# A change to a kernel

A Trainium2 kernel in raw Bass. Each change is traced through the code before it is run; then its result is given, and at the end why.

## The kernel

This version passes the check below.

~~~python
import numpy as np
import concourse.bass as bass
import concourse.mybir as mybir
F32 = mybir.dt.float32
I32 = mybir.dt.int32
ALU = mybir.AluOpType
ACT = mybir.ActivationFunctionType
BATCH, FIELDS, EMBED, DENSE = 1024, 32, 64, 16
HID1, HID2 = 512, 256
P = 128
HALVES = 2
ROWS = BATCH // HALVES
BLOCKS = BATCH // P
GROUPS = FIELDS // 2
FOURS = FIELDS // 4
TILES = FIELDS * (FIELDS - 1) // 4
SLOTS = TILES // 2
FC = (2 * TILES + DENSE) // P
CHUNK_TILES = P // 2
N1, N2 = HID1 // P, HID2 // P
K_LOAD = 8
K_AHEAD = 3
KP_RING = 3
PROD_RING = 12
LAG = 4
RAW_RING = 16
REST = 192
WIDTH = 256
STAGES = (1, 1, 1, 1)
LAST = len(STAGES) - 1
STAGES_PER_HALF = ROWS // WIDTH
BATCH_UNITS = (5, 6, 5)
MIX0_ODD, GROUP_AT, MIX0_EVEN, MIX1_AT, MIX1_RING = 0, 1, 2 * GROUPS + 1, 2 * GROUPS + 2, 4
PLACES = MIX1_AT + MIX1_RING
def mixed_fields(m, i):
    if m % 2 == 0:
        return (4 * m, 4 * m + 3) if i == 0 else (4 * m + 1, 4 * m + 3)
    return (4 * m + 2, 4 * m + 1) if i == 0 else (4 * m + 2, 4 * m)
def slot_order():
    order = []
    for k in range(2, GROUPS):
        for a in range(2 * (k // 2)):
            order.append(((2 * a, (k, None)), (2 * a + 1, (k, None))))
        if k >= 5 and (k % 4 == 1 or k == GROUPS - 1):
            m = 2 * ((k - 5) // 4) if k < GROUPS - 1 else FOURS - 2
            order.append(((4 * m, (2 * m + 1, None)), (4 * m + 1, (0, m))))
            order.append(((4 * m + 4, (0, m + 1)), (4 * m + 5, (2 * m + 3, None))))
            if m % 4 == 2:
                order.append(((4 * m - 6, (1, m - 2)), (4 * m - 1, (1, m - 1))))
                order.append(((4 * m + 2, (1, m)), (4 * m + 7, (1, m + 1))))
    return order
SLOT = slot_order()
assert len(SLOT) == SLOTS
assert all(a[0] % 2 == 0 and b[0] % 2 == 1 for a, b in SLOT)
def partners(tile):
    factor, m = tile[1]
    return (2 * factor, 2 * factor + 1) if m is None else mixed_fields(m, factor)
TILE = [tile for slot in SLOT for tile in slot]
assert len({frozenset((tile[0], f)) for tile in TILE for f in partners(tile)}) == 2 * TILES
def group_place(st, k):
    return GROUP_AT + GROUPS * (st % 2) + k
def mixed_place(i, m):
    if i == 0:
        return MIX0_ODD if m % 2 else MIX0_EVEN
    return MIX1_AT + m % MIX1_RING
def factor_place(st, tile):
    factor, m = tile[1]
    return group_place(st, factor) if m is None else mixed_place(factor, m)
def groups_of(tile):
    owner, (factor, m) = tile
    return [owner // 2, factor] if m is None else [owner // 2, 2 * m, 2 * m + 1]
LOOKUP = (0, 2, 4)
SMALL = 1000
SMALL_P, SMALL_C = 125, 8
HOT_UNITS = 2 * SMALL_C * WIDTH // (2 * ROWS)
UNIT_SLOTS = ROWS // WIDTH
UNIT = [(st, s) for st in range(len(STAGES)) for s in range(0, SLOTS, UNIT_SLOTS)]
UNITS = len(UNIT)
CHUNK_UNITS = CHUNK_TILES // (2 * UNIT_SLOTS)
def unit_slots(u):
    return range(UNIT[u][1], UNIT[u][1] + UNIT_SLOTS)
def unit_at(st, s):
    return (st * SLOTS + s) // UNIT_SLOTS
def batches():
    out = []
    for st in range(len(STAGES)):
        for c in range(0, SLOTS // UNIT_SLOTS, CHUNK_UNITS):
            first, end = c, min(c + CHUNK_UNITS, SLOTS // UNIT_SLOTS)
            for n in BATCH_UNITS:
                out.append((st, unit_at(st, 0) + first, min(n, end - first)))
                first += out[-1][2]
            assert first == end
    return out
BATCHES = batches()
BATCH_OF = [b for b, (st, u, n) in enumerate(BATCHES) for i in range(n)]
def batch_tiles(b):
    st, first, n = BATCHES[b]
    return [(2 * s + q, u, i, q) for u in range(first, first + n) for i, s in enumerate(unit_slots(u))
            for q in range(2)]
def summed_behind(b):
    st, first, n = BATCHES[b + 1]
    return first + min(LAG, n) - 1
def chunk_end(st, c):
    t = min((c + 1) * CHUNK_TILES, TILES) - 1
    return BATCH_OF[unit_at(st, t // 2)]
def mix_unit(st, m):
    k = min(2 * m + 2, GROUPS - 1)
    return unit_at(st, next(s for s in range(SLOTS) if SLOT[s][0][1] == (k, None))) + 2
def mixed_free(st, m):
    places = [mixed_place(i, m) for i in range(2)]
    before = [u for u in range(mix_unit(st, m)) for s in unit_slots(u) for tile in SLOT[s]
              if tile[1][1] is not None and mixed_place(*tile[1]) in places]
    return max(before) + 1 if before else 0
def gather_order():
    gathers, events = [], []
    for st, n in enumerate(STAGES):
        for k in range(0, GROUPS, n):
            first = len(gathers)
            if st or k not in LOOKUP:
                gathers += [(g, st) for g in range(k, k + n)]
            events.append((st, k, n, range(first, len(gathers))))
    return gathers, events
GATHER, EVENT = gather_order()
EVENT_OF = [e for e, (st, k, n, raws) in enumerate(EVENT) for r in raws]
def lookup_of(e):
    st, k, n, raws = EVENT[e]
    return LOOKUP.index(k) if st == 0 and k in LOOKUP else None
def group_event(st, k):
    return next(e for e, (s, first, n, raws) in enumerate(EVENT) if s == st and first <= k < first + n)
TRANSPOSE_AT = [0, 0, 0, 1, 2, 4, 7, 10, 13, 17, 23, 25, 31, 36, 41, 47, 52, 57, 61, 63, 64, 66, 69, 72, 75, 79, 85,
                87, 93, 98, 103, 109, 114, 119, 123, 125, 126, 128, 131, 134, 137, 141, 147, 149, 155, 160, 165,
                171, 176, 181, 185, 187, 188, 190, 193, 196, 199, 203, 209, 211, 217, 222, 227, 233]
assert len(TRANSPOSE_AT) == len(EVENT)
assert all(TRANSPOSE_AT[group_event(UNIT[u][0], g)] <= u
           for u in range(UNITS) for s in unit_slots(u) for tile in SLOT[s] for g in groups_of(tile))
def events_at(u):
    return [e for e in range(len(EVENT)) if TRANSPOSE_AT[e] == u]
def fours_at(u):
    return [m for m in range(FOURS) if mix_unit(UNIT[u][0], m) == u]
def feature_place(t, n):
    c, i = divmod(t, CHUNK_TILES)
    return c, 32 * (i % 4) + 2 * (i // 4) + n
def dense_row(n):
    used = 2 * (TILES - (FC - 1) * CHUNK_TILES) // 4
    return 32 * (n // (32 - used)) + used + n % (32 - used)
def pairwise_tower(nc, dense, ids, hot_ids, row_no, tables, kd, ident_in, sel_in, w1, b1, w2, b2, w3, out):
    from contextlib import ExitStack
    ctx = ExitStack()
    with ctx:
        def sb(name, shape, dt=F32):
            return ctx.enter_context(nc.sbuf_tensor(name, shape, dt))
        def sem(name):
            return ctx.enter_context(nc.semaphore(name))
        ids_sb = sb("ids_sb", [P, BLOCKS, FIELDS], I32)
        raw = sb("raw", [P, RAW_RING, 2, 2, EMBED])
        pair = sb("pair", [P, PLACES, WIDTH])
        k_sb = sb("k_sb", [P, SLOTS, P])
        prod = sb("prod", [P, PROD_RING, 2, ROWS])
        z_sb = sb("z_sb", [P, FC, BATCH])
        w3_sb = sb("w3_sb", [P, N2, 32])
        hot_ids_sb = sb("hot_ids_sb", [P, len(LOOKUP), 2, WIDTH], I32)
        row_sb = sb("row_sb", [P, SMALL_C])
        b1_sb = sb("b1_sb", [P, N1])
        b2_sb = sb("b2_sb", [P, N2])
        ident = sb("ident", [P, P])
        ones_sel = sb("ones_sel", [P, 64])
        rest = sb("rest", [P, REST])
        T_SLOTS = len(LOOKUP) * 2 * SMALL_C * EMBED // P
        table_sb = k_sb[:, SLOTS - T_SLOTS:SLOTS, :].rearrange("p a n -> p (a n)").rearrange(
            "p (i n c e) -> p i n c e", i=len(LOOKUP), n=2, c=SMALL_C)
        def hot(i, n, c):
            at = (SMALL_C * n + c) * WIDTH
            return prod[0:SMALL_P, HOT_UNITS * i + at // (2 * ROWS), at // ROWS % 2, at % ROWS:at % ROWS + WIDTH]
        W_SLOTS = (FC * HID1 + N1 * HID2) // P
        w1_sb = k_sb[:, 0:FC * N1, :].rearrange("p (c a) n -> p c (a n)", c=FC)
        w2_sb = k_sb[:, FC * N1:W_SLOTS, :].rearrange("p (c a) n -> p c (a n)", c=N1)
        h1_sb = prod[:, 0:4, :, :].rearrange("p (h a) b n -> p h (a b) n", h=HALVES)
        h2_sb = prod[:, 4:6, :, :]
        y_sb = prod[:, 6, 0, :]
        kp = [ctx.enter_context(nc.psum_tensor(f"kp{i}", [P, 2, ROWS], F32)) for i in range(KP_RING)]
        z_ps = ctx.enter_context(nc.psum_tensor("z_ps", [P, WIDTH], F32))
        tr_ps = ctx.enter_context(nc.psum_tensor("tr_ps", [P, ROWS], F32))
        K_LOADS = [(j, min(j + K_LOAD, SLOTS)) for j in range(0, SLOTS, K_LOAD)]
        ids_in = sem("ids_in")
        consts_in = sem("consts_in")
        row_no_in = sem("row_no_in")
        hot_ids_in = [sem(f"hot_ids_in{i}") for i in range(len(LOOKUP))]
        table_in = [sem(f"table_in{i}") for i in range(len(LOOKUP))]
        hot_ready = sem("hot_ready")
        raw_in = [sem(f"raw_in{i}") for i in range(RAW_RING)]
        k_in = [sem(f"k_in{j}") for j in range(len(K_LOADS))]
        weights_in = sem("weights_in")
        dense_in = sem("dense_in")
        rested = sem("rested")
        transposed = sem("transposed")
        evacuated = sem("evacuated")
        mixed_copied = sem("mixed_copied")
        mixed_in = [sem(f"mixed_in{i}") for i in range(MIX1_RING)]
        kp_done = sem("kp_done")
        prod_done = sem("prod_done")
        reduced = sem("reduced")
        z_out = sem("z_out")
        z_last = sem("z_last")
        mlp_done = sem("mlp_done")
        mlp_out = sem("mlp_out")
        y_stored = sem("y_stored")
        MLP = [(1, h, n) for h in range(HALVES) for n in range(N1)]
        MLP += [(2, h, n) for h in range(HALVES) for n in range(N2)] + [(3, 0, 0)]
        def mlp_at(layer, h, n):
            return MLP.index((layer, h, n))
        def mixed_use(st, m):
            return st * (FOURS // MIX1_RING) + m // MIX1_RING
        block = ctx.enter_context(nc.Block())
        @block.sync
        def _(sp):
            def load_k(j):
                first, end = K_LOADS[j]
                sp.dma_start(k_sb[:, first:end, :], kd[:, first:end, :]).then_inc(k_in[j], 16)
            def mix_across(st, m):
                sp.wait_ge(evacuated, group_event(st, 2 * m) + 1)
                if mixed_free(st, m):
                    sp.wait_ge(prod_done, mixed_free(st, m))
                low, high = slice(0, 64), slice(64, 128)
                to, of = (low, high) if m % 2 == 0 else (high, low)
                sp.dma_start(pair[to, mixed_place(1, m), :], pair[of, group_place(st, 2 * m), :]).then_inc(mixed_in[m % MIX1_RING], 16)
            def load_hot_ids(i):
                sp.dma_start(hot_ids_sb[0:SMALL_P, i, :, :],
                             hot_ids[i:i + 1, :, :].broadcast_to([SMALL_P, 2, WIDTH])).then_inc(hot_ids_in[i], 16)
            def load_tables(i):
                for n in range(2):
                    table = tables[2 * LOOKUP[i] + n].rearrange("(p c) e -> p c e", c=SMALL_C)
                    sp.dma_start(table_sb[0:SMALL_P, i, n, :, :], table).then_inc(table_in[i], 16)
            load_hot_ids(0)
            sp.dma_start(row_sb[0:SMALL_P, :], row_no).then_inc(row_no_in, 16)
            load_tables(0)
            load_hot_ids(1)
            load_tables(1)
            load_k(0)
            load_hot_ids(2)
            load_tables(2)
            for j in range(1, K_AHEAD):
                load_k(j)
            for u in range(UNITS):
                st, s = UNIT[u]
                for m in fours_at(u):
                    mix_across(st, m)
                j = s // K_LOAD
                if st == 0 and s % K_LOAD == 0 and j + K_AHEAD < len(K_LOADS):
                    sp.wait_ge(kp_done, u + 1)
                    load_k(j + K_AHEAD)
                if st == LAST and s == W_SLOTS:
                    sp.wait_ge(kp_done, u)
                    sp.dma_start(w1_sb, w1).then_inc(weights_in, 16)
                    sp.dma_start(w2_sb, w2).then_inc(weights_in, 16)
                    sp.dma_start(w3_sb[:, :, :], w3).then_inc(weights_in, 16)
                    sp.dma_start(b1_sb[:, :], b1).then_inc(weights_in, 16)
                    sp.dma_start(b2_sb[:, :], b2).then_inc(weights_in, 16)
        @block.gpsimd
        def _(pool):
            pool.wait_ge(ids_in, 16)
            for r, (g, b) in enumerate(GATHER):
                if r >= RAW_RING and EVENT_OF[r - RAW_RING] != (EVENT_OF[r - RAW_RING - 1] if r > RAW_RING else None):
                    pool.wait_ge(transposed, EVENT_OF[r - RAW_RING] + 1)
                for i in range(2):
                    for n in range(2):
                        f = 2 * g + n
                        nc.gpsimd.indirect_dma_start(
                            raw[:, r % RAW_RING, i, n, :], None, tables[f],
                            bass.IndirectOffsetOnAxis(ap=ids_sb[:, 2 * b + i, f:f + 1], axis=0),
                        ).then_inc(raw_in[r % RAW_RING], 16)
                        nc.gpsimd.memset(rest[:, :], 0.0).then_inc(rested, 1)
                        pool.wait_ge(rested, 4 * r + 2 * i + n + 1)
        @block.scalar
        def _(act):
            act.dma_start(ids_sb[:, :, :], ids).then_inc(ids_in, 16)
            act.dma_start(ident[:, :], ident_in).then_inc(consts_in, 16)
            act.dma_start(ones_sel[:, :], sel_in).then_inc(consts_in, 16)
            act.dma_start(z_sb[:, FC - 1, :], dense).then_inc(dense_in, 16)
            def evacuate(e):
                st, k, n, raws = EVENT[e]
                if st >= 2 and k == 0:
                    act.wait_ge(prod_done, unit_at(st - 1, 0))
                act.wait_ge(transposed, e + 1)
                nc.scalar.activation(pair[:, group_place(st, k):group_place(st, k) + n, :],
                                     tr_ps[:, 0:n * WIDTH].rearrange("p (n w) -> p n w", n=n),
                                     ACT.Copy).then_inc(evacuated, 1)
            def mix_copies(st, m):
                act.wait_ge(evacuated, group_event(st, 2 * m + 1) + 1)
                if mixed_free(st, m):
                    act.wait_ge(prod_done, mixed_free(st, m))
                a, b = mixed_place(0, m), mixed_place(1, m)
                k = group_place(st, 2 * m)
                one, both = (slice(0, 64), slice(64, 128)) if m % 2 == 0 else (slice(64, 128), slice(0, 64))
                nc.scalar.activation(pair[one, a, :], pair[one, k, :], ACT.Copy).then_inc(mixed_copied, 1)
                nc.scalar.activation(pair[both, a:b + 1:b - a, :],
                                     pair[both, k + 1:k + 2, :].broadcast_to([64, 2, WIDTH]),
                                     ACT.Copy).then_inc(mixed_copied, 1)
            def features_out(st, c):
                act.wait_ge(reduced, chunk_end(st, c) + 1)
                nc.scalar.activation(z_sb[:, c, st * WIDTH:(st + 1) * WIDTH], z_ps[:, :], ACT.Copy).then_inc(z_out, 1)
            for u in range(UNITS):
                st, s = UNIT[u]
                for c in range(FC - 1):
                    if u == summed_behind(chunk_end(st, c)) + 1:
                        features_out(st, c)
                for e in events_at(u):
                    evacuate(e)
                for m in fours_at(u):
                    mix_copies(st, m)
            act.wait_ge(weights_in, 5 * 16)
            for i in range(len(MLP)):
                layer, h, n = MLP[i]
                src = kp[(UNITS + i) % KP_RING]
                act.wait_ge(mlp_done, i + 1)
                if i == 0:
                    act.wait_ge(reduced, len(BATCHES))
                if layer == 1:
                    nc.scalar.activation(h1_sb[:, h, n, :], src[:, 0, :], ACT.Relu,
                                         bias=b1_sb[:, n:n + 1]).then_inc(mlp_out, 1)
                elif layer == 2:
                    nc.scalar.activation(h2_sb[:, h, n, :], src[:, 0, :], ACT.Relu,
                                         bias=b2_sb[:, n:n + 1]).then_inc(mlp_out, 1)
                else:
                    nc.scalar.activation(y_sb[0:64, :], src[0:64, 0, :], ACT.Copy).then_inc(mlp_out, 1)
            act.wait_ge(mlp_out, len(MLP))
            act.dma_start(out, y_sb[0:64:32, :]).then_inc(y_stored, 16)
            act.wait_ge(y_stored, 16)
        @block.vector
        def _(dve):
            def add_dense(st):
                dve.wait_ge(reduced, chunk_end(st, FC - 1) + 1)
                dve.wait_ge(dense_in, 16)
                last = z_sb[:, FC - 1, st * WIDTH:(st + 1) * WIDTH]
                nc.vector.tensor_tensor(last, z_ps[:, :], last, ALU.add).then_inc(z_last, 1)
            def wait_factors(st, tiles):
                for owner, (k, m) in tiles:
                    if m is None:
                        dve.wait_ge(evacuated, group_event(st, k) + 1)
                    else:
                        dve.wait_ge(mixed_copied, 2 * (st * FOURS + m + 1))
                        if k == 1:
                            dve.wait_ge(mixed_in[m % MIX1_RING], 16 * (mixed_use(st, m) + 1))
            dve.wait_ge(row_no_in, 16)
            for i in range(len(LOOKUP)):
                dve.wait_ge(hot_ids_in[i], 16)
                for c in range(SMALL_C):
                    for n in range(2):
                        nc.vector.tensor_scalar(hot(i, n, c), hot_ids_sb[0:SMALL_P, i, n, :],
                                                row_sb[0:SMALL_P, c:c + 1], None,
                                                ALU.is_equal).then_inc(hot_ready, 1)
            for u in range(UNITS):
                st, s = UNIT[u]
                if u < PROD_RING and u % HOT_UNITS == 0:
                    dve.wait_ge(transposed, group_event(0, LOOKUP[u // HOT_UNITS]) + 1)
                if st and u == summed_behind(chunk_end(st - 1, FC - 1)) + 1:
                    add_dense(st - 1)
                if u >= PROD_RING and BATCH_OF[u - PROD_RING] != BATCH_OF[u - PROD_RING - 1]:
                    dve.wait_ge(reduced, BATCH_OF[u - PROD_RING] + 1)
                tiles = [tile for x in unit_slots(u) for tile in SLOT[x]]
                if len({factor_place(st, tile) for tile in tiles}) == 1:
                    wait_factors(st, tiles[:1])
                    place = factor_place(st, tiles[0])
                    dve.wait_ge(kp_done, u + 1)
                    nc.vector.tensor_tensor(
                        prod[:, u % PROD_RING, :, :].rearrange("p q (i n) -> p (q i) n", i=UNIT_SLOTS),
                        kp[u % KP_RING][:, :, :].rearrange("p q (i n) -> p (q i) n", i=UNIT_SLOTS),
                        pair[:, place:place + 1, :].broadcast_to([P, 2 * UNIT_SLOTS, WIDTH]),
                        ALU.mult).then_inc(prod_done, 1)
                else:
                    wait_factors(st, tiles)
                    dve.wait_ge(kp_done, u + 1)
                    for i in range(UNIT_SLOTS):
                        a, b = [factor_place(st, tile) for tile in tiles[2 * i:2 * i + 2]]
                        last = nc.vector.tensor_tensor(prod[:, u % PROD_RING, :, i * WIDTH:(i + 1) * WIDTH],
                                                       kp[u % KP_RING][:, :, i * WIDTH:(i + 1) * WIDTH],
                                                       pair[:, a:b + 1:b - a, :], ALU.mult)
                    last.then_inc(prod_done, 1)
            add_dense(LAST)
        @block.tensor
        def _(pe):
            pe.wait_ge(consts_in, 2 * 16)
            def transpose_event(e):
                st, k, n, raws = EVENT[e]
                if e:
                    pe.wait_ge(evacuated, e)
                lookup = lookup_of(e)
                if lookup is not None:
                    pe.wait_ge(table_in[lookup], 2 * 16)
                    for c in range(SMALL_C):
                        for i in range(2):
                            pe.wait_ge(hot_ready, 2 * (SMALL_C * lookup + c) + i + 1)
                            last = nc.tensor.matmul(tr_ps[64 * i:64 * i + 64, 0:WIDTH],
                                                    table_sb[0:SMALL_P, lookup, i, c, :], hot(lookup, i, c),
                                                    start=(c == 0), stop=(c == SMALL_C - 1), skip_group_check=True)
                for r in raws:
                    g, b = GATHER[r]
                    pe.wait_ge(raw_in[r % RAW_RING], (r // RAW_RING + 1) * 4 * 16)
                    for i in range(2):
                        to = (g - k) * WIDTH + i * P
                        last = nc.tensor.transpose(tr_ps[:, to:to + P],
                                                   raw[:, r % RAW_RING, i, :, :].rearrange("p a n -> p (a n)"),
                                                   ident[:, :])
                last.then_inc(transposed, 1)
            def products(u):
                st, s = UNIT[u]
                if u >= KP_RING:
                    pe.wait_ge(prod_done, u - KP_RING + 1)
                for i, x in enumerate(unit_slots(u)):
                    if st == 0 and x % K_LOAD == 0:
                        pe.wait_ge(k_in[x // K_LOAD], 16)
                    for q in range(2):
                        owner = SLOT[x][q][0]
                        rows = slice(64 * q, 64 * q + 64)
                        pe.wait_ge(evacuated, group_event(st, owner // 2) + 1)
                        last = nc.tensor.matmul(kp[u % KP_RING][:, q, i * WIDTH:(i + 1) * WIDTH], k_sb[rows, x, :],
                                                pair[rows, group_place(st, owner // 2), :],
                                                start=True, stop=True)
                last.then_inc(kp_done, 1)
            def reductions(b):
                st, first, n = BATCHES[b]
                tiles = batch_tiles(b)
                c = tiles[0][0] // CHUNK_TILES
                if tiles[0][0] == 0 and st:
                    pe.wait_ge(z_last, st)
                elif tiles[0][0] and tiles[0][0] % CHUNK_TILES == 0:
                    pe.wait_ge(z_out, st * (FC - 1) + c)
                pe.wait_ge(prod_done, first + n)
                for t, u, i, q in tiles:
                    g = t % 4
                    col = 2 * ((t % CHUNK_TILES) // 4)
                    last = nc.tensor.matmul(z_ps[32 * g:32 * g + 32, :], ones_sel[:, 30 - col:62 - col],
                                            prod[:, u % PROD_RING, q, i * WIDTH:(i + 1) * WIDTH],
                                            start=(t % CHUNK_TILES < 4),
                                            stop=(t % CHUNK_TILES >= CHUNK_TILES - 4 or t >= TILES - 4),
                                            skip_group_check=True)
                last.then_inc(reduced, 1)
            def mlp_step(i):
                layer, h, n = MLP[i]
                after = (h + 1) * STAGES_PER_HALF
                if i < KP_RING:
                    pe.wait_ge(prod_done, UNITS + i - KP_RING + 1)
                else:
                    pe.wait_ge(mlp_out, i - KP_RING + 1)
                dst = kp[(UNITS + i) % KP_RING]
                if layer == 1:
                    for c in range(FC):
                        if c < FC - 1:
                            pe.wait_ge(z_out, (after - 1) * (FC - 1) + c + 1)
                        else:
                            pe.wait_ge(z_last, after)
                        last = nc.tensor.matmul(dst[:, 0, :], w1_sb[:, c, n * P:(n + 1) * P],
                                                z_sb[:, c, h * ROWS:(h + 1) * ROWS],
                                                start=(c == 0), stop=(c == FC - 1))
                elif layer == 2:
                    for c in range(N1):
                        pe.wait_ge(mlp_out, mlp_at(1, h, c) + 1)
                        last = nc.tensor.matmul(dst[:, 0, :], w2_sb[:, c, n * P:(n + 1) * P], h1_sb[:, h, c, :],
                                                start=(c == 0), stop=(c == N1 - 1))
                else:
                    for c in range(N2):
                        for half in range(HALVES):
                            pe.wait_ge(mlp_out, mlp_at(2, half, c) + 1)
                            last = nc.tensor.matmul(dst[32 * half:32 * half + 32, 0, :], w3_sb[:, c, :],
                                                    h2_sb[:, half, c, :], start=(c == 0), stop=(c == N2 - 1),
                                                    skip_group_check=True)
                last.then_inc(mlp_done, 1)
            for u in range(UNITS):
                for e in events_at(u):
                    transpose_event(e)
                products(u)
                b = BATCH_OF[u]
                if b and u == summed_behind(b - 1):
                    reductions(b - 1)
            pe.wait_ge(weights_in, 5 * 16)
            mlp_step(0)
            reductions(len(BATCHES) - 1)
            for i in range(1, len(MLP)):
                mlp_step(i)
def kernel(**inputs):
    import numpy as _np
    import concourse.bacc as _bacc
    from concourse import mybir as _mybir
    from concourse.bass_utils import run_bass_kernel_spmd as _run
    tables = [_np.asarray(inputs[f"tbl_{f}"]) for f in range(FIELDS)]
    small = [f for f in range(FIELDS) if tables[f].shape[0] == SMALL][:2 * len(LOOKUP)]
    others = [f for f in range(FIELDS) if f not in small]
    field_at = [small.pop(0) if i // 2 in LOOKUP else others.pop(0) for i in range(FIELDS)]
    tables = [tables[f] for f in field_at]
    pair_no = {}
    for r in range(FIELDS):
        for c in range(r + 1, FIELDS):
            pair_no[(r, c)] = len(pair_no)
    pairs = len(pair_no)
    kin = _np.asarray(inputs["L0_rec_kernel"])
    k_order = _np.zeros((SLOTS, 2, 2), _np.int64)
    w1_rows = _np.zeros((FC, P), _np.int64)
    for s in range(SLOTS):
        for q in range(2):
            owner = SLOT[s][q][0]
            for n, partner in enumerate(partners(SLOT[s][q])):
                first, second = field_at[owner], field_at[partner]
                p = pair_no[(min(first, second), max(first, second))]
                k_order[s, owner % 2, n] = p if first < second else pairs + p
                w1_rows[feature_place(2 * s + q, n)] = p
    dense = _np.asarray(inputs["dense_ctx"])
    dense_rows = _np.zeros((P, BATCH), dense.dtype)
    for n in range(DENSE):
        w1_rows[FC - 1, dense_row(n)] = pairs + n
        dense_rows[dense_row(n)] = dense[:, n]
    kt = _np.concatenate([kin.transpose(2, 1, 0), kin], axis=1)
    kt = kt[:, k_order.reshape(-1), :].reshape(EMBED, SLOTS, 2, 2, EMBED)
    kd = kt.transpose(2, 0, 1, 3, 4).reshape(P, SLOTS, P)
    w1 = _np.asarray(inputs["W_top1"])[w1_rows.reshape(-1)].reshape(FC, P, HID1).transpose(1, 0, 2)
    w2 = _np.asarray(inputs["W_top2"]).reshape(N1, P, HID2).transpose(1, 0, 2)
    w3 = _np.zeros((P, N2, 32), _np.float32)
    w3[:, :, 0] = _np.asarray(inputs["W_top3"]).reshape(N2, P).transpose(1, 0)
    b1 = _np.asarray(inputs["b_top1"]).reshape(N1, P).transpose(1, 0)
    b2 = _np.asarray(inputs["b_top2"]).reshape(N2, P).transpose(1, 0)
    ids_in = _np.asarray(inputs["ids"])[:, field_at]
    ids = ids_in.reshape(BLOCKS, P, FIELDS).transpose(1, 0, 2)
    hot_ids = _np.stack([ids_in[0:WIDTH, 2 * k:2 * k + 2].transpose(1, 0) for k in LOOKUP])
    row_no = _np.arange(SMALL, dtype=_np.float32).reshape(SMALL_P, SMALL_C)
    sel = _np.zeros((P, 64), _np.float32)
    sel[0:64, 30] = 1.0
    sel[64:128, 31] = 1.0
    arrays = {"dense": dense_rows, "ids": ids, "hot_ids": hot_ids, "row_no": row_no, "ident": _np.eye(P, dtype=_np.float32), "sel": sel}
    for f in range(FIELDS):
        arrays[f"tbl_{f}"] = tables[f]
    arrays.update(kd=kd, w1=w1, b1=b1, w2=w2, b2=b2, w3=w3)
    nc = _bacc.Bacc("TRN2", target_bir_lowering=False, num_devices=1)
    feed, ap = {}, {}
    for name, a in arrays.items():
        a = _np.ascontiguousarray(a)
        feed[f"in_{name}"] = a
        ap[name] = nc.dram_tensor(f"in_{name}", a.shape, _mybir.dt.from_np(a.dtype), kind="ExternalInput").ap()
    out = nc.dram_tensor("out_y", (HALVES, ROWS), _mybir.dt.float32, kind="ExternalOutput").ap()
    pairwise_tower(nc, ap["dense"], ap["ids"], ap["hot_ids"], ap["row_no"], [ap[f"tbl_{f}"] for f in range(FIELDS)], ap["kd"],
                   ap["ident"], ap["sel"], ap["w1"], ap["b1"], ap["w2"], ap["b2"], ap["w3"], out)
    r = _run(nc, [feed], core_ids=[0])
    return r.results[0]["out_y"].reshape(BATCH, 1)
~~~

## The check

Each version is built for the chip and then run in the instruction-level simulator with its race detector on. The run must end, and the outputs must be finite and agree with the reference within bounds. A version can fail by a data race, a semaphore race, a deadlock, NaN or inf, wrong values, a read of memory that it has not written, or a refusal by the build. The simulator fills memory that was never written with NaN and refuses most reads of bytes that still belong to an earlier tile. The race detector takes semaphore waits and drains, with what follows from them, as order. Queue order serves between TensorE's matmuls and transposes, except in the row-tile case below; on another engine it does not order a compute instruction's write after an earlier compute instruction's read, whatever the distance. It also counts as data races, when nothing orders them, two engines on one PSUM bank and 32-partition quadrant, reads included; two matmuls from different row tiles of one tiling mode into one bank and quadrant; and two Pool instructions in which different Q7 cores both read or both write the same 16 partitions, the cores being counted from each operand's start partition. A wait on an engine's compute instruction covers its earlier compute instructions. Most reads of SBUF or PSUM bytes last written under another tensor's name are refused, padding included.

## Change 1, to the kernel above

~~~diff
--- before.py
+++ after.py
@@ -69,7 +69,7 @@
 def groups_of(tile):
     owner, (factor, m) = tile
     return [owner // 2, factor] if m is None else [owner // 2, 2 * m, 2 * m + 1]
-LOOKUP = (0, 2, 4)
+LOOKUP = (0, 2, 4, 6)
 SMALL = 1000
 SMALL_P, SMALL_C = 125, 8
 HOT_UNITS = 2 * SMALL_C * WIDTH // (2 * ROWS)
@@ -127,7 +127,7 @@
     return LOOKUP.index(k) if st == 0 and k in LOOKUP else None
 def group_event(st, k):
     return next(e for e, (s, first, n, raws) in enumerate(EVENT) if s == st and first <= k < first + n)
-TRANSPOSE_AT = [0, 0, 0, 1, 2, 4, 7, 10, 13, 17, 23, 25, 31, 36, 41, 47, 52, 57, 61, 63, 64, 66, 69, 72, 75, 79, 85,
+TRANSPOSE_AT = [0, 0, 0, 1, 2, 4, 7, 9, 13, 15, 20, 25, 31, 36, 41, 47, 52, 57, 61, 63, 64, 66, 69, 71, 75, 79, 85,
                 87, 93, 98, 103, 109, 114, 119, 123, 125, 126, 128, 131, 134, 137, 141, 147, 149, 155, 160, 165,
                 171, 176, 181, 185, 187, 188, 190, 193, 196, 199, 203, 209, 211, 217, 222, 227, 233]
 assert len(TRANSPOSE_AT) == len(EVENT)
@@ -168,7 +168,12 @@
         T_SLOTS = len(LOOKUP) * 2 * SMALL_C * EMBED // P
         table_sb = k_sb[:, SLOTS - T_SLOTS:SLOTS, :].rearrange("p a n -> p (a n)").rearrange(
             "p (i n c e) -> p i n c e", i=len(LOOKUP), n=2, c=SMALL_C)
+        H_SLOTS = 2 * SMALL_C * WIDTH // P
+        hot_last = k_sb[:, SLOTS - T_SLOTS - H_SLOTS:SLOTS - T_SLOTS, :].rearrange(
+            "p a n -> p (a n)").rearrange("p (x n) -> p x n", n=WIDTH)
         def hot(i, n, c):
+            if HOT_UNITS * i >= PROD_RING:
+                return hot_last[0:SMALL_P, SMALL_C * n + c, :]
             at = (SMALL_C * n + c) * WIDTH
             return prod[0:SMALL_P, HOT_UNITS * i + at // (2 * ROWS), at // ROWS % 2, at % ROWS:at % ROWS + WIDTH]
         W_SLOTS = (FC * HID1 + N1 * HID2) // P
@@ -236,8 +241,9 @@
             load_hot_ids(1)
             load_tables(1)
             load_k(0)
-            load_hot_ids(2)
-            load_tables(2)
+            for i in range(2, len(LOOKUP)):
+                load_hot_ids(i)
+                load_tables(i)
             for j in range(1, K_AHEAD):
                 load_k(j)
             for u in range(UNITS):
~~~

### Trace

1. The hunks, in order.
- `LOOKUP` becomes `(0, 2, 4, 6)`. It touches the lengths of `hot_ids_in`, `table_in` and `hot_ids_sb`, `T_SLOTS`, `GATHER`, `EVENT`, `lookup_of` and the host's `small` and `hot_ids`.
- `TRANSPOSE_AT` changes at index 7 (10 to 9), 9 (17 to 15), 10 (23 to 20) and 23 (72 to 71).
- `hot_last` is a new view of `k_sb`, and `hot` returns it when `HOT_UNITS * i >= PROD_RING`.
- The sync queue loads ids and tables for i = 2 and 3 in a loop, after `load_k(0)`.

2. Sizes. `TILES` = 248, `SLOTS` = 124, `UNITS` = 248, and each stage has 62 units. `HOT_UNITS` = 2·8·256/1024 = 4, so i = 0, 1, 2 fill prod units 0–3, 4–7 and 8–11. For i = 3, 12 >= 12 selects `hot_last`. `T_SLOTS` = 4·2·8·64/128 = 32, so the tables occupy slots 92–123, eight per lookup. `H_SLOTS` = 2·8·256/128 = 32, so `hot_last` is slots 60–91. Its 32·128 = 4096 columns form 16 rows of 256, and the largest index is 8·1+7 = 15. It neither overlaps the tables nor leaves `k_sb`.

3. Space. In bytes per partition: ids 1024, raw 16384, pair 38·1024 = 38912, k 63488, prod 49152, z 16384, w3 256, hot ids 8192, row/b1/b2 56, ident 512, ones 256, rest 768. The sum is 195384, against about 212992 usable by the Trainium skill's SBUF page. The margin is some 17 KB. Only hot ids grew, by 2048. Semaphores grow by two, to somewhat over 60, against the 256 on the core, of which some are reserved.

4. Can a K load overwrite `hot_last` or table bytes still in use? The early loads 0, 1 and 2 cover slots 0–23. `load_k(j + K_AHEAD)` is issued at unit 4j after `sp.wait_ge(kp_done, u + 1)`. Load 3 (u = 0) covers 24–31, and load 6 (u = 12) covers 48–55. Load 7 covers 56–63 and is the first to touch slot 60; it is issued at j = 4, u = 16, behind `kp_done >= 17`. Load 11 (88–95) is issued at u = 32, and load 15 (120–123) at u = 48.

The last reader is event 6, since stage 0 has one event per group. `TRANSPOSE_AT[6]` = 7, so its matmuls precede `products(7)` on PE. PE matmuls complete in program order (Trainium skill, TensorE page), so `kp_done >= 17` covers them. The DVE writes precede those matmuls through `hot_ready`, and the table DMAs precede them through `table_in`. Write-after-read and write-after-write are both ordered.

5. Who writes the new bytes before they are read? DVE's prologue waits `hot_ids_in[3]` for 16 and writes `hot(3, n, c)` in the order c, n. The increments for i = 3 are numbers 49 to 64. PE waits `2 * (SMALL_C * lookup + c) + i + 1`: 49 for c = 0, i = 0 and 64 for c = 7, i = 1. The orders agree. Both writer and reader use partitions 0–124 under the name `k_sb`. Table 3 sits at slots 116–123, and PE waits 2·16 on its own semaphore, the full total of its two DMAs. The later loads write all 128 partitions of these slots before K is read, guarded by `k_in`.

6. Operand legality. `tensor_scalar` reads SBUF int32 with an SBUF pointer scalar and writes fp32 SBUF, all starting at partition 0. The matmul reads a contiguous 256-column moving operand. Output halves start at partitions 0 and 64 with 256 fp32 columns, inside one 2 KiB bank. `start=(c == 0)` clears only the quadrants its half writes. The two halves interleave safely because they lie in different quadrants.

7. Does DVE need a fourth prod guard? `if u < PROD_RING and u % HOT_UNITS == 0` fires at u = 0, 4 and 8, with `LOOKUP` entries 0, 2 and 4. These are events 0, 2 and 4, transposed at units 0, 0 and 2. Lookup 3 does not live in `prod`, so unit 12 needs none. Closed.

8. Gathers. Stage 0 now gathers groups 1, 3, 5, 7, 8, …, 15, which is 12, so there are 60 in all. For r = 16, Pool waits for event 1 (value 2); r = 17, event 3; r = 18, event 5; r = 19, event 7 (value 8); r = 20, event 8. The last, r = 59, waits on r = 43, which is stage 2, k = 15, event 47. Every event holds at most one raw, so the condition is true at each r past 16. Event 6 has an empty `raws`, but `last` is set by the lookup matmuls. PE waits `(r // RAW_RING + 1) * 64`, matching four DMAs per use of a ring place.

Does a slot's next gather meet an earlier wait on the same semaphore? Pool issues it only after `transposed` for the previous occupant, which follows PE's wait on it. Closed.

9. Earlier transposes. The changed list reads 7, 9, 13, 15, 20, 25 and 66, 69, 71, 75: non-decreasing, still 64 entries. Moving earlier keeps the assertion `TRANSPOSE_AT[...] <= u`. The moved events belong to stages 0 and 1, whose pair places are written for the first time then, so no old reader is overwritten.

10. Can the moved events deadlock PE and ACT? PE's event e waits `evacuated >= e`, that is evacuate(e−1), issued by ACT at unit `TRANSPOSE_AT[e-1]`, no later than PE's unit. ACT work ahead of it is `features_out` and `mix_copies` of earlier units, or a `features_out` at that same unit. `features_out` needs a reduction PE issued at the preceding unit. `mix_copies` at unit v needs evacuations ACT has already issued and `prod_done` of at most v units, whose products PE has already issued. For example event 9 at unit 15 needs event 8 at unit 13, and event 10 at unit 20 needs event 9. The event at 71 is e = 23 and needs e = 22 at 69. No cycle appears. DVE's prologue waits only on input DMAs, so event 6 at unit 7 cannot wait on itself.

11. `tr_ps` sharing. Event 6's matmuls wait `evacuated >= 6`, so ACT has finished reading event 5. Event 7 waits 7. ACT reads after `transposed >= e + 1`. The bank is never accessed by two engines together.

12. Host side. `hot_ids` becomes (4, 2, 256), matching `hot_ids[i:i + 1, :, :]`. The K order and W1 rows follow `field_at`, so a new permutation stays consistent. `small.pop(0)` now needs eight tables of 1000 rows; the table sizes come from `setup_inputs`, which is not printed. The slice `[:2 * len(LOOKUP)]` shows only that the list may be longer.

13. Weighing. The riskiest new access is `load_k(7)` writing over `hot_last` from slot 60; `sp.wait_ge(kp_done, u + 1)` at u = 16 closes it, nine units after event 6. The schedule edits only move transposes earlier, in order. What stays open is the count of small tables. The forecast is a pass.

Verdict before the run: it passes the check (chance of passing: 90 in 100).

### Result

The version passed the check. It also gave the right result on a Trainium2 chip.

## Why change 1 passed

A near version deadlocked:

~~~text
DeadlockException: Deadlock detected!
simulate(): machine quiescent with 22 timeline(s) still parked — deadlock:
  core 0 I-1458: parked on SemWait { wait: SyncWait { sync_type: semaphore, id: 147, ant_name: Some("transposed"), wait_mode: sem_ge_imm, wait_value: Some(6), wait_reg: None }, receive_overhead_ns: 8 }
  core 0 I-1810: parked on SemWait { wait: SyncWait { sync_type: semaphore, id: 106, ant_name: Some("hot_ids_in3"), wait_mode: sem_ge_imm, wait_value: Some(16), wait_reg: None }, receive_overhead_ns: 7 }
[cut]
~~~

From that version to this one:

~~~diff
--- before.py
+++ after.py
@@ -242,6 +242,7 @@
             load_tables(1)
             load_k(0)
-            load_hot_ids(2)
-            load_tables(2)
+            for i in range(2, len(LOOKUP)):
+                load_hot_ids(i)
+                load_tables(i)
             for j in range(1, K_AHEAD):
                 load_k(j)
~~~

It holds because every wait that the fourth lookup adds has its producer. With `LOOKUP` at four entries, DVE's prologue waits `hot_ids_in[i]` for 16 up to i = 3, and PE waits `table_in[lookup]` for 2·16. The new loop `for i in range(2, len(LOOKUP))` issues `load_hot_ids(i)` and `load_tables(i)` for i = 3.

The near version loaded only i = 2 at that point, so nothing raised `hot_ids_in3`. The message shows I-1810 parked on exactly that wait for 16. DVE stands in its prologue, so `prod_done` stays 0 and PE stops at `products(3)`, on `prod_done` >= 1. Event 5, due at unit 4, is never transposed, which fits the other wait, `transposed` >= 6. That waiter is likely ACT's `evacuate(5)` or Pool's gather r = 18; the message does not say which. The deciding rule, that a wait needs an increment, comes from the code and the message.

The riskiest reuse is `hot_last` at slots 60–91. `load_k(7)`, covering 56–63, is issued at unit 16 behind `kp_done` >= 17, after PE has read lookup 3 at event 6, unit 7. Removing that wait was not run.

The trace in hindsight. The forecast was right. Step 5 decided it: the 16 new `hot_ready` increments, 49 to 64, match PE's waits, and table 3 has two DMAs on its own semaphore. Step 5 takes the raise of `hot_ids_in[3]` from the loader loop named in step 1 without quoting it; that is the line whose absence deadlocked the near version. Step 4 rightly closed the overwrite of slots 60–91. Step 12 rested on `setup_inputs`, which is not printed; the pass settles that enough tables of 1000 rows exist.

To carry over. When a tuple sizes lists of semaphores and the loops that wait on them, check that each loader call written with a literal index was extended too, and that later loads into a borrowed buffer wait for its last reader.
